# A change to a kernel

A Trainium2 kernel in raw Bass. Each change is traced through the code before it is run; then its result is given, and at the end why.

## The inputs

The reference program's inputs, by name, type and shape:

~~~text
x: float32 [8, 512, 256]
cond_8: float32 [8, 8]
L0_cond_skill_gate: float32 [8, 256, 1024]
L0_cond_skill_up: float32 [8, 256, 1024]
L0_cond_skill_down: float32 [8, 1024, 256]
L0_cond_shared_gate: float32 [256, 1024]
L0_cond_shared_up: float32 [256, 1024]
L0_cond_shared_down: float32 [1024, 256]
L1_cond_W_base: float32 [256, 256]
L1_cond_b_base: float32 [256]
L1_cond_As: float32 [8, 16, 256]
L1_cond_Bs: float32 [8, 256, 16]
~~~

## The kernel

This version passes the check below. Parts that the changes do not touch are left out, as marked.

~~~python
from contextlib import ExitStack
import concourse.bass as bass
from concourse import mybir
ALU = mybir.AluOpType
ACT = mybir.ActivationFunctionType
AX_X = mybir.AxisListType.X
F32 = mybir.dt.float32
F32R = mybir.dt.float32r
U32 = mybir.dt.uint32
P = 128
TOP_K = 2
MOE_SCALE = 1.0 / 12
LORA_SCALE = 32.0 / 16
GATE, UP = 0, 1
S2, S3, S4, S1, A11, A22, A12 = range(7)
B11, B21, B22, T1, T2, T3, T4 = range(7)
A21, B12 = S1, T1
BLOCKS_A = [[A11, A12], [A21, A22]]
BLOCKS_B = [[B11, B12], [B21, B22]]
PRODUCTS = [(0, A11, B11, True), (2, S1, T1, True), (3, S3, T3, True), (1, S2, T2, True),
            (0, A12, B21, False), (2, S4, B22, False), (3, A22, T4, False)]
NP = len(PRODUCTS)
BANKS = [0, 2, 3, 1]
def cond_resid_kernel(nc, x, cond, skill_gate, skill_up, skill_down, shared_gate, shared_up,
                      shared_down, w_base, b_base, lora_a, lora_b, out):
    B, S, H = x.shape
    E, _, I = skill_gate.shape
    R = lora_a.shape[1]
    HC = H // P
    IC = I // P
    PAIRS = IC // 2
    PW = 2 * P
    TT = S // P
    K = TOP_K * IC
    Q = B // 2
    NU = Q * PAIRS
    assert HC == 2 and TT == 4 and E * R == P and H == 256 and S == 512 and E == 8
    assert PAIRS == 4 and Q == 4
    L1_STEP = 5
    CONST_STEP = 3
    BW_STEP = 5
# ... lines 42 to 48 stand in the diff
    SEVEN = [1, 3, 5, 6, 7]
    FIRST_SEVEN = SEVEN[1:]
    WHOLE_FIRST = len(SEVEN) - len(FIRST_SEVEN)
    NS = len(SEVEN)
    HS = S // 2
    with ExitStack() as ctx:
        def sb(name, shape, dt=F32):
            return ctx.enter_context(nc.sbuf_tensor(name, shape, dt))
        def psum(name):
            return ctx.enter_context(nc.psum_tensor(name, [P, 512], F32))
        def sem(name):
            return ctx.enter_context(nc.semaphore(name))
        wide = sb("wide", [P, PAIRS, 2 * 2 * NP * P], F32R)
        sh_dn = sb("sh_dn", [P, 2 * PAIRS * 2 * H], F32R)
        xc = [sb(f"xc{n}", [P, 2 * NP * S], F32R) for n in range(2)]
        inner_s = [sb(f"inner_{n}", [P, 4, S], F32R) for n in ("hi", "lo")]
        raw01 = sb("raw01", [P, 2, 6 * PW])
        xbuf = sb("xbuf", [P, 12 * PW])
        post = sb("post", [P, 11 * S])
        stage = sb("stage", [P, 2, HC * S])
        b_t = sb("b_t", [P, H])
        w_id = sb("w_id", [P, HC * H])
        w_eff = sb("w_eff", [P, HC * H])
        bias = sb("bias", [P, H])
        bias_t = sb("bias_t", [P, HC])
        ident = sb("ident", [P, P])
        logits = sb("logits", [P, B, E])
        top = sb("top", [P, B, 8])
        top_e = sb("top_e", [P, B, 8], U32)
# ... lines 78 to 171 left out
        def ex_left(par, n_s, hl, part, n):
# ... lines 173 to 175 left out
            return ex_gu(hl, SEVEN[n_s] % PAIRS, part, c, p)
# ... lines 177 to 263 left out
        mul_done = sem("mul_done")
# ... lines 265 to 287 left out
        ex_s_made = sem("ex_s_made")
        ex_s_hi = sem("ex_s_hi")
        ex_s_split = sem("ex_s_split")
        gu_hi = sem("gu_hi")
        ex_t1_made = sem("ex_t1_made")
        ex_t_made = sem("ex_t_made")
        ex_t_hi = sem("ex_t_hi")
        ex_t_ready = sem("ex_t_ready")
        ident_zero = sem("ident_zero")
        ident_ready = sem("ident_ready")
        s1_made = sem("s1_made")
        s_made = sem("s_made")
        t_made = sem("t_made")
        v_done = sem("v_done")
        c22_done = sem("c22_done")
        x_rows = x.rearrange("b (p t) h -> b p t h", t=TT)
        out_rows = out.rearrange("b (p t) h -> b p t h", t=TT)
        sk_gate = skill_gate.rearrange("e (c p) i -> e p c i", p=P)
        sk_up = skill_up.rearrange("e (c p) i -> e p c i", p=P)
        sk_down = skill_down.rearrange("e (j c p) h -> e j p c h", p=P, c=2)
        FIRST = [0, 2, 1, 3]
        FIRST_DONE = [[0, 4, 1, 5], [2, 6, 3, 7]]
        def nth(u, t):
            return 4 * u + (FIRST[t] if u == 0 else t) + 1
        def blocks(u, part, t):
            return (FIRST_DONE[part][t] if u == 0 else 8 * u + 4 * part + t) + 1
        def matrix_no(u, part):
            return 2 * (u - PAIRS) + part
        def products(u, part, n):
            return 8 * PAIRS + NP * matrix_no(u, part) + n + 1
        def rights(q, n):
            return 4 if q == 0 else 4 + NP * (q - 1) + n
# ... lines 320 to 329 stand in the diff
            return sum(2 * pr < k for pr in sevens_of(first)) + (0 if first else b * NS - WHOLE_FIRST)
        def whole(b, k, first):
            now = k - 2 * sum(2 * pr < k for pr in sevens_of(first))
            return now if first else b * (K - 2 * NS) + 2 * WHOLE_FIRST + now
        def seven_no(b, n_s):
            return b * NS + n_s - WHOLE_FIRST
        block = ctx.enter_context(nc.Block())
        @block.sync
        def _(sp):
            sg = shared_gate.rearrange("(c p) i -> p c i", p=P)
            su = shared_up.rearrange("(c p) i -> p c i", p=P)
            sd = shared_down.rearrange("(j c p) h -> j p c h", p=P, c=2)
            def load_gate_up(j):
                cols = slice(j * PW, (j + 1) * PW)
                sp.dma_start(raw_part(j % 2, GATE), sg[:, :, cols]).then_inc(sh_landed[j], 16)
                sp.dma_start(raw_part(j % 2, UP), su[:, :, cols]).then_inc(sh_landed[j], 16)
            def load_down(j):
                sp.dma_start(raw_dn(j % 2).rearrange("p (c h) -> p c h", c=2), sd[j]).then_inc(dn_landed[j], 16)
            def load_routed(b, s, pairs):
                e = sp.value_load(top_e[0:1, b, s:s + 1], min_val=0, max_val=E - 1)
                gate = sk_gate[bass.ds(e, 1)].rearrange("e p c i -> (e p) c i")
                up = sk_up[bass.ds(e, 1)].rearrange("e p c i -> (e p) c i")
                down = sk_down[bass.ds(e, 1)].rearrange("e j p c h -> (e j) p c h")
                for j in pairs:
                    if s > 0:
                        sp.wait_ge(weights_ready, b * (TOP_K * PAIRS) + j + 1)
                    else:
                        sp.wait_ge(weights_ready, b * (TOP_K * PAIRS) - PAIRS + j + 1)
                    fill_slot(j, gate, up, down)
# ... lines 359 to 462 left out
            sp.wait_ge(ex_t_ready, 2)
# ... lines 464 to 531 left out
        def _(pool):
# ... lines 533 to 585 left out
            for u in range(NU):
# ... lines 587 to 593 left out
                if u == NU - 2:
                    pool.wait_ge(ex_t_ready, 1)
# ... lines 596 to 620 left out
            def sums_of_weights(b, n_s, b_first=False):
                s_, j = divmod(SEVEN[n_s], PAIRS)
                st = seven_no(b, n_s)
                pool.wait_ge(raw_landed[j], b * (48 * TOP_K) + 48 * (s_ + 1))
                if not (b_first and SEVEN[n_s] == FIRST_SEVEN[0]):
                    pool.wait_ge(ex_s_split, st)
                v = gu_of(raw[j]).rearrange("p g (c i) -> p g c i", c=HC)
                a11, a12 = v[:, :, 0, P:PW], v[:, :, 1, P:PW]
                a21, a22 = v[:, :, 0, 0:P], v[:, :, 1, 0:P]
                s1, s2, s3, s4 = (s_tmp[:, :, n, :] for n in (S1, S2, S3, S4))
                G.tensor_tensor(s1, a21, a22, ALU.add).then_inc(ex_s1_made, 1)
                G.tensor_tensor(s3, a11, a21, ALU.subtract)
                pool.wait_ge(ex_s1_made, 2 * st + 1)
                G.tensor_tensor(s2, s1, a11, ALU.subtract).then_inc(ex_s1_made, 1)
                pool.wait_ge(ex_s1_made, 2 * st + 2)
                G.tensor_tensor(s4, a12, s2, ALU.subtract).then_inc(ex_s_made, 1)
            def ex_c22(b, n_s):
                st = seven_no(b, n_s)
                pool.wait_ge(ex_v_done, st + 1)
                pool.wait_ge(ex_u1_done, st + 1)
                for part in (GATE, UP):
                    half = slice(part * HS, (part + 1) * HS)
                    last = G.tensor_tensor(ex_v[:, half], ex_v[:, half], ex_u1[:, half], ALU.add)
                last.then_inc(ex_c22_done, 1)
            def row(b, first, last):
                if first:
                    add_shared(Q - 1)
                    pool.wait_ge(sh_stored, 16 * B)
                    sums_of_weights(b, 1, True)
                else:
                    sums_of_weights(b, 1)
                    ex_c22(b, 0)
# ... lines 653 to 660 stand in the diff
                ex_c22(b, 4)
            row(0, True, False)
            with pool.Fori(1, B - 1) as i:
                row(i, False, False)
            row(B - 1, False, True)
        @block.tensor
        def _(pe):
            PASSES = [(0, 0), (0, 1), (1, 0)]
            def product(dst, left_, right_, start, stop, adds=False):
                for n, (a, b) in enumerate(PASSES):
                    last = pe.matmul(dst, left_[a], right_[b], start=start and n == 0,
                                     stop=stop and n == len(PASSES) - 1, skip_group_check=adds)
                return last
            def output(j, part, t, bank):
                for c in range(HC):
                    last = product(ring[bank][:], [left(j, hl, part, BLOCKS_A[t // 2][c]) for hl in range(2)],
                                   [right(0, hl, BLOCKS_B[c][t % 2]) for hl in range(2)], c == 0, c == HC - 1)
                last.then_inc(product_done, 1)
            def first_gate(r):
                for c in range(HC):
                    if r == 0:
                        pe.wait_ge(left_hi, c + 1)
                    pe.wait_ge(right_hi, 2 * r + c + 1)
                    for i, bank in ((0, 0), (1, 2)):
                        if r > 0 and c == 0:
                            pe.wait_ge(sh_gelu, i + 1)
                        pe.matmul(ring[bank][:], left(0, 0, GATE, BLOCKS_A[i][c]), right(0, 0, BLOCKS_B[c][r]),
                                  start=c == 0, stop=False)
                    if r == 0:
# ... lines 690 to 712 left out
            def outputs(u, part):
                for t in range(4):
# ... lines 715 to 718 left out
                    elif u == 1:
# ... lines 720 to 723 left out
            def matrix(u, part):
# ... lines 725 to 727 left out
                for n, (bank, a, b, opens) in enumerate(PRODUCTS):
# ... lines 729 to 735 left out
                    elif n in (1, 2):
# ... lines 737 to 740 left out
                    elif n == 3:
# ... lines 742 to 745 left out
                    elif n in (4, 5):
# ... lines 747 to 770 left out
                    last = pe.transpose(dst[:, t * P:(t + 1) * P], src[:, t, c * P:(c + 1) * P], ident[:])
                last.then_inc(turned, 1)
            pe.wait_ge(ident_ready, 1)
            for _ in range(13):
                pe.transpose(ring[3][:, 0:P], ident[:], ident[:])
            pe.wait_ge(x_landed[0], 16)
            for c in range(HC):
                turn(acc[0][c], x_nat, c)
            for _ in range(5):
                pe.transpose(ring[3][:, 0:P], ident[:], ident[:])
            first_unit()
            for u in range(1, NU):
                if u < PAIRS:
                    outputs(u, GATE)
                    shared_down_part(u - 1, 0)
                    outputs(u, UP)
                    shared_down_part(u - 1, 1)
                else:
                    matrix(u, GATE)
                    shared_down_part(u - 1, 0)
                    matrix(u, UP)
                    shared_down_part(u - 1, 1)
            def project(par, k, dst, part):
                j, p = k % IC // 2, k % 2
                for c in range(HC):
                    last = product(dst[:], [ex_gu(hl, j, part, c, p) for hl in range(2)],
                                   [x_cur(par, hl)[:, c * S:(c + 1) * S] for hl in range(2)],
                                   c == 0, c == HC - 1)
                return last
            def seven_products(b, par, k, n_s, first):
                st = seven_no(b, n_s)
                for n, (bank, a_, b_, opens) in enumerate(PRODUCTS):
                    if n == 1 and first:
                        pe.wait_ge(ex_t_ready, 1)
                    if n < 3 and k // 2 - 1 in sevens_of(first):
                        pe.wait_ge([ex_mul, ex_c_done, ex_c_done][n], [3 * st - 2, 2 * st - 1, 2 * st][n])
                    elif n == 0:
                        pe.wait_ge(gelu_done, whole(b, k - 1, first))
                    elif n == 1:
                        pe.wait_ge(mul_done, whole(b, k - 1, first))
                    elif n == 2:
                        pe.wait_ge(mul_done, whole(b, k, first))
                    elif n == 3:
                        pe.wait_ge(ex_copied, 2 * st + 1)
                    elif n in (4, 5):
                        pe.wait_ge(ex_copied, 2 * st + n - 3)
                    else:
                        pe.wait_ge(ex_v_done, st + 1)
                    for part in (GATE, UP):
                        last = product(ring[bank][:, part * HS:(part + 1) * HS],
                                       [ex_left(par, n_s, hl, part, a_) for hl in range(2)],
                                       [ex_right(par, hl, b_) for hl in range(2)],
                                       opens and part == GATE and n != 3, True, True)
                    last.then_inc(ex_product, 1)
            def down_chunk(k, first):
                return 1 - k % 2 if k // 2 in sevens_of(first) else k % 2
            def down(b, k, first):
                j, p = k % IC // 2, down_chunk(k, first)
                pe.wait_ge(inner_ready, b * K + k + 1)
                for m in range(HC):
                    last = product(ps_acc[m][:], [ex_dn(hl, j, p, m) for hl in range(2)],
                                   [v[:, k % 4, :] for v in inner_s], k == 0, k == K - 1)
                    if k == K - 1 and m < HC - 1:
                        last.then_inc(sum_done, 1)
                last.then_inc(down_done, 1)
            def fold(b):
# ... lines 837 to 849 left out
            def down_last():
                b = B - 1
                def one(m, k, hl_w, hl_x):
                    return pe.matmul(ps_acc[m][:], ex_dn(hl_w, k % IC // 2, down_chunk(k, False), m), inner_s[hl_x][:, k % 4, :],
                                     start=False, stop=k == K - 1 and (hl_w, hl_x) == (0, 1))
                for m in range(HC):
                    for k in (K - 2, K - 1):
                        pe.wait_ge(inner_hi, b * K + k + 1)
                        one(m, k, 0, 0)
                        one(m, k, 1, 0)
                        pe.wait_ge(inner_ready, b * K + k + 1)
# ... lines 861 to 897 left out
            def row(b, par, first, steps=range(K)):
                for k in steps:
# ... lines 900 to 905 left out
                    if k // 2 in sevens_of(first):
                        if k % 2 == 0:
                            seven_products(b, par, k, SEVEN.index(k // 2), first)
# ... lines 909 to 913 left out
                    behind_seven = k // 2 - 1 in sevens_of(first) or (k < 2 and not first)
                    st = seventh(b, k, first)
                    if behind_seven:
                        if k % 2 == 0:
                            pe.wait_ge(ex_mul, 3 * st - 2)
                    elif k >= 2:
                        pe.wait_ge(gelu_done, whole(b, k - 1, first))
                    elif k == 0:
# ... lines 922 to 925 left out
                    if behind_seven:
                        pe.wait_ge(ex_c_done, 2 * st - 1 + k % 2)
                    elif k >= 2:
# ... lines 929 to 937 left out
                    if k == 1 and not first:
                        down(b - 1, K - 2, False)
                        down(b - 1, K - 1, False)
                    if k == 2:
                        pe.wait_ge(acc0_out, 2 * Q)
                    if k >= 2 and k // 2 - 1 not in sevens_of(first):
                        down(b, k - 2, first)
                    elif k > 2 and k % 2 == 1:
# ... lines 946 to 958 left out
            with pe.Fori(0, (B - 2) // 2) as i:
                row(i * 2 + 1, 1, False, range(TURN_STEP, K))
                row(i * 2 + 2, 0, False)
                row(i * 2 + 3, 1, False, range(TURN_STEP))
            row(B - 1, 1, False, range(TURN_STEP, K))
# ... lines 964 to 966 left out
        def _(act):
# ... lines 968 to 974 left out
            def split_sums(j):
                act.wait_ge(s_made, j + 1)
                act.wait_ge(product_done, 8 * (j + 1))
                take_hi(lefts(j, 0, slice(0, 2), S2, S1 + 1), s_tmp).then_inc(left_hi, 1)
# ... lines 979 to 1079 left out
            split_sums(0)
            for u in range(1, NU):
# ... lines 1082 to 1129 left out
                if q == 0:
                    split_sums(u)
# ... lines 1132 to 1149 left out
            def split_sums_w(b, par, n_s, b_first):
                st = seven_no(b, n_s)
                act.wait_ge(ex_s_made, st + 1)
                if not b_first or SEVEN[n_s] > FIRST_SEVEN[1]:
                    act.wait_ge(ex_product, (st - 1) * NP)
                take_hi(sums_w(par, n_s, 0), s_tmp).then_inc(ex_s_hi, 1)
            def ex_copy_out(b, k, n_s, first):
                st = seven_no(b, n_s)
                if first and SEVEN[n_s] == FIRST_SEVEN[0]:
                    act.wait_ge(turned_w, 1)
                    act.wait_ge(a_ready, 1)
                elif SEVEN[n_s] == L1_STEP // 2 + 1:
                    act.wait_ge(o_ready, b * 2)
                for n, to, bank in ((0, ring[1][:], 0), (1, ex_v, 2)):
                    act.wait_ge(ex_product, st * NP + n + 1)
                    if n == 0:
                        if k // 2 - 1 in sevens_of(first):
                            act.wait_ge(ex_u1_done, st)
                        else:
                            act.wait_ge(gelu_done, whole(b, k, first))
                    else:
                        act.wait_ge(ex_mul, 3 * st)
                    nc.scalar.copy(to, ring[bank][:]).then_inc(ex_copied, 1)
            def ex_copy_u1(n_s, b):
                st = seven_no(b, n_s)
                act.wait_ge(ex_product, st * NP + 4)
                nc.scalar.copy(ex_u1, ring[1][:]).then_inc(ex_u1_done, 1)
            def ex_gelu_of(b, k, n_s, first):
                st = seven_no(b, n_s)
                act.wait_ge(ex_product, st * NP + 5)
                act.wait_ge(mul_done, whole(b, k, first))
                gelu_of(gelu[0][:, 0:HS], ring[0][:, 0:HS]).then_inc(ex_gelu, 1)
                act.wait_ge(ex_c_done, 2 * st + 1)
                gelu_of(gelu[0][:, HS:S], ex_c12[:, 0:HS]).then_inc(ex_gelu, 1)
                act.wait_ge(ex_c_done, 2 * st + 2)
                act.wait_ge(ex_c22_done, st + 1)
                gelu_of(gelu[1].rearrange("p (t n) -> p t n", t=2), ex_c2[:, :, 0:HS]).then_inc(ex_gelu, 1)
            def ex_inner_hi(b, k, n_s):
                st = seven_no(b, n_s)
                for i in range(2):
                    act.wait_ge(ex_mul, 3 * st + 2 + i)
# ... lines 1191 to 1197 stand in the diff
                    if pr >= 2 * PAIRS:
                        if not last:
                            split_routed(b + 1, 0, pr - 2 * PAIRS, seven, down_done, b * K + 2 * pr - 6)
                    elif pr >= PAIRS:
                        split_routed(b, 1, pr - PAIRS, seven, down_done, b * K + 2 * pr - 6)
                    elif first:
                        split_routed(b, 0, pr, seven, product_done, products(NU - PAIRS + pr, UP, NP - 1))
                    else:
                        split_routed(b, 0, pr, seven, down_done, b * K + 2 * pr - 6)
                def split_sums(n_s):
                    if n_s < NS:
                        split_sums_w(b, par, n_s, first)
                    elif not last:
                        split_sums_w(b + 1, 1 - par, n_s - NS, False)
                def fold_hi():
                    act.wait_ge(w_eff_done, b + 1)
                    take_hi(w_eff_s[0], w_eff[:]).then_inc(w_eff_hi, 1)
                for k in range(K):
                    if k // 2 in sevens_of(first):
                        if k % 2 == 0:
                            n_s = SEVEN.index(k // 2)
                            if k // 2 - 1 in sevens_of(first):
                                ex_inner_hi(b, k - 2, n_s - 1)
# ... lines 1221 to 1232 stand in the diff
                    act.wait_ge(gate_done, whole(b, k, first) + 1)
                    if k < 2 and first:
                        act.wait_ge(sh_mul, 4 * (NU - 1) + k + 1)
                    elif k // 2 - 1 in sevens_of(first) or k < 2:
                        act.wait_ge(ex_mul, 3 * seventh(b, k, first))
                    else:
                        act.wait_ge(mul_done, whole(b, k - 1, first))
# ... lines 1240 to 1247 stand in the diff
                        if not first:
                            act.wait_ge(fold_done, b)
                        nc.scalar.activation(bw_s[0], b_t[:], ACT.Identity, scale=coef_now[:, par, TOP_K:TOP_K + 1])\
                            .then_inc(bw_hi, 1)
                    act.wait_ge(mul_done, whole(b, k, first) + 1)
                    if k >= 4 or not first:
                        act.wait_ge(down_done, b * K + k - 3)
                    else:
                        act.wait_ge(sh_down_done, 2 * NU - 1 + k // 2)
                    take_hi(inner_s[0][:, k % 4, :], inner[k % 2]).then_inc(inner_hi, 1)
                    if k == 1 and not first:
# ... lines 1259 to 1264 stand in the diff
                        act.wait_ge(layer1_landed, 6 * 16)
                        act.wait_ge(product_done, products(NU - 1, UP, NP - 1))
                        act.wait_ge(rights_stored, 32 * (Q - 1))
                        take_hi(a_s[0], a_nat).then_inc(a_hi, 1)
                    if k == X_STEP and not last:
                        act.wait_ge(xf_landed, b * 16 + 16)
                        if first:
                            act.wait_ge(sums_stored, 16)
                            take_hi(x_cur(1, 0), xf).then_inc(x_hi, 1)
                        else:
                            act.wait_ge(ex_product, (b * NS - WHOLE_FIRST) * NP)
                            take_hi(x_cur(1 - par, 0)[:, HS:S], xf[:, HS:S]).then_inc(x_hi, 1)
            row(0, 0, True, False)
            with act.Fori(0, (B - 2) // 2) as i:
                row(i * 2 + 1, 1, False, False)
                row(i * 2 + 2, 0, False, False)
            row(B - 1, 1, False, True)
            for n, (c, cols) in enumerate(LAST_PARTS):
                act.wait_ge(x1_done, (B - 1) * 2 + n + 1)
                take_hi(x1_s[0][:, c, cols], x1[:, c * S:(c + 1) * S][:, cols]).then_inc(x1_hi, 1)
        @block.vector
        def _(dve):
            V = nc.vector
            def take_lo(dst, src, hi):
                return V.tensor_tensor(dst, src, hi.bitcast(F32), ALU.subtract)
            def split_left(j):
                dve.wait_ge(left_hi, LEFT_BLOCKS[j])
                take_lo(lefts(j, 1, slice(0, 2), S1, A12 + 1), raw4(j), lefts(j, 0, slice(0, 2), S1, A12 + 1))\
                    .then_inc(left_ready, 1)
            def split_sums(j):
                dve.wait_ge(left_hi, LEFT_SUMS[j])
                take_lo(lefts(j, 1, slice(0, 2), S2, S1 + 1), s_tmp, lefts(j, 0, slice(0, 2), S2, S1 + 1))\
                    .then_inc(left_ready, 1)
            def split_shared_down(j):
                dve.wait_ge(sh_dn_hi, j + 1)
                take_lo(shared_down_pair(1, j), raw_dn(j % 2), shared_down_pair(0, j)).then_inc(sh_dn_ready, 1)
            def split_right(qn, n, src, done):
                dve.wait_ge(right_hi, done)
                if qn > 0 and n in (B11, B21, B22):
                    take_lo(both(right(qn, 1, n)), src, both(right(qn, 0, n))).then_inc(right_ready, 1)
                else:
                    take_lo(right(qn, 1, n), src, right(qn, 0, n)).then_inc(right_ready, 1)
            def turn_x(qn, r):
                dve.wait_ge(x_landed[r], 16 + 128 * qn)
                if qn > 1:
                    dve.wait_ge(right_hi, rights(qn - 1, NP))
                    dve.wait_ge(right_ready, rights(qn - 1, NP))
                dve.wait_ge(xt_stored[r], 32 * qn)
                blk = x_blk1 if qn == 1 and r == 1 else x_blk
                for c in range(HC):
                    V.transpose(xt(r, c), blk[:, c, :]).then_inc(xt_in, 1)
            def split_sums_x(to, b):
                dve.wait_ge(ex_t_hi, b + 1)
                take_lo(to[1], t_tmp, to[0]).then_inc(ex_t_ready, 1)
# ... lines 1319 to 1324 stand in the diff
            def mul_block(u, t, bank):
                dve.wait_ge(sh_gelu, nth(u, t))
                dve.wait_ge(product_done, blocks(u, UP, t))
                if u > 0:
                    dve.wait_ge(sh_inner_hi, 4 * (u - 1) + t + 1)
                V.tensor_tensor(i_t[t], g_t[t], ring[bank][:], ALU.mult).then_inc(sh_mul, 1)
            def sums(u, part):
                m = matrix_no(u, part)
                dve.wait_ge(product_done, products(u, part, 2))
                dve.wait_ge(copied, 2 * m + 2)
                V.tensor_tensor(v57, ring[3][:], v57, ALU.add).then_inc(v_done, 1)
                dve.wait_ge(product_done, products(u, part, 3))
                V.tensor_tensor(u1, ring[1][:], u1, ALU.add).then_inc(u1_done, 1)
            def off_diagonals(u, part):
                m = matrix_no(u, part)
                dve.wait_ge(u1_done, m + 1)
                for n in range(2):
                    to = (g_t if part == GATE else i_t)[1 + n]
                    dve.wait_ge(product_done, products(u, part, 5 + n))
                    if part == UP:
                        dve.wait_ge(sh_inner_hi, 4 * (u - 1) + 2 + n)
                    V.tensor_tensor(to, ring[2 + n][:], u1, ALU.add).then_inc(c_done, 1)
            def shared_mul(u, t):
                dve.wait_ge(sh_gelu, 4 * u + t + 1)
                m = matrix_no(u, UP)
                if t == 0:
                    dve.wait_ge(product_done, products(u, UP, 4))
                    dve.wait_ge(sh_inner_hi, 4 * (u - 1) + 1)
                    V.tensor_tensor(i_t[0], g_t[0], ring[0][:], ALU.mult).then_inc(sh_mul, 1)
# ... lines 1354 to 1426 left out
            split_sums(0)
            for u in range(1, NU):
# ... lines 1429 to 1431 left out
                if q > 0:
                    sums(u, GATE)
# ... lines 1434 to 1451 left out
                if u == PAIRS:
                    split_sums(PAIRS - 1)
# ... lines 1454 to 1468 left out
                if q > 0:
                    sums(u, UP)
# ... lines 1471 to 1477 left out
                else:
# ... lines 1479 to 1484 left out
                    if u < PAIRS - 1:
                        split_sums(u)
# ... lines 1487 to 1504 left out
            def layer1_sum(b):
                dve.wait_ge(base_landed, b * 16 + 16)
                for m in range(HC):
                    if m < HC - 1:
                        dve.wait_ge(sum_done, b + 1)
                    else:
                        dve.wait_ge(down_done, b * K + K)
                    V.tensor_tensor(x1[:, m * S:(m + 1) * S], ps_acc[m][:], base[:, m * S:(m + 1) * S],
                                    ALU.add).then_inc(x1_done, 1)
            def layer1_lo(b):
                dve.wait_ge(x1_hi, b * 2 + 2)
                take_lo(x1_s[1], x1.rearrange("p (c s) -> p c s", c=HC), x1_s[0]).then_inc(x1_ready, 1)
            def fold_lo(b):
                dve.wait_ge(w_eff_hi, b + 1)
                take_lo(w_eff_s[1], w_eff[:], w_eff_s[0]).then_inc(w_eff_ready, 1)
            def turn_output(b):
                dve.wait_ge(out_landed, b * 128)
                dve.wait_ge(o_t_done, b * 2 + 2)
                V.transpose(stage[:, 0, :], post[:, 0:2 * S]).then_inc(o_ready, 2)
            def split_sums_w(b, par, n_s):
                dve.wait_ge(ex_s_hi, seven_no(b, n_s) + 1)
                take_lo(sums_w(par, n_s, 1), s_tmp, sums_w(par, n_s, 0)).then_inc(ex_s_split, 1)
            def ex_inner(par, s, to, g, up):
                V.scalar_tensor_tensor(out=to, in0=g, scalar=coef_now[:, par, s:s + 1], in1=up,
                                       op0=ALU.mult, op1=ALU.mult).then_inc(ex_mul, 1)
            def inner_rest(b, k):
                dve.wait_ge(inner_hi, b * K + k + 2)
                at = slice(k % 4, k % 4 + 2)
                take_lo(inner_s[1][:, at, :], inner_both, inner_s[0][:, at, :]).then_inc(inner_ready, 2)
# ... lines 1534 to 1540 stand in the diff
                    inner_rest_of(b, k - 2, 0)
                dve.wait_ge(ex_product, st * NP + 3)
                dve.wait_ge(ex_copied, 2 * st + 2)
# ... lines 1544 to 1551 stand in the diff
                dve.wait_ge(ex_product, st * NP + 6)
                dve.wait_ge(ex_u1_done, st + 1)
                V.tensor_tensor(ex_c12, ring[2][:], ex_u1, ALU.add).then_inc(ex_c_done, 1)
                dve.wait_ge(ex_product, st * NP + 7)
                V.tensor_tensor(ex_c21, ring[3][:], ex_u1, ALU.add).then_inc(ex_c_done, 1)
                dve.wait_ge(ex_gelu, 3 * st + 2)
                dve.wait_ge(ex_c_done, 2 * st + 1)
                ex_inner(par, s, inner[0][:, HS:S], gelu[0][:, HS:S], ex_c12[:, HS:S])
                dve.wait_ge(ex_gelu, 3 * st + 3)
                dve.wait_ge(ex_c_done, 2 * st + 2)
                dve.wait_ge(ex_mul, 3 * st + 2)
# ... lines 1563 to 1569 stand in the diff
                        split_routed(b, pr // PAIRS, pr % PAIRS, pr in sevens_of(first))
                    elif not last:
                        split_routed(b + 1, 0, pr - 2 * PAIRS, pr - 2 * PAIRS in SEVEN)
                def split_sums(n_s):
                    if n_s < NS:
                        split_sums_w(b, par, n_s)
                    elif not last:
                        split_sums_w(b + 1, 1 - par, n_s - NS)
                def fold_sum():
                    dve.wait_ge(fold_done, b + 1)
                    dve.wait_ge(w_id_done, HC)
                    V.tensor_tensor(w_eff[:], ps_misc[0][:], w_id[:], ALU.add).then_inc(w_eff_done, 1)
                def rest_of_x():
                    dve.wait_ge(x_hi, b + 2)
                    cols = slice(0, 2 * S) if first else slice(HS, S)
                    take_lo(x_cur(1 - par, 1)[:, cols], xf[:, cols], x_cur(1 - par, 0)[:, cols]).then_inc(x_ready, 1)
                for k in range(K):
# ... lines 1587 to 1602 stand in the diff
                    dve.wait_ge(gelu_done, whole(b, k, first) + 1)
                    dve.wait_ge(up_done, whole(b, k, first) + 1)
                    if k % 2 == 0 and not (k == 0 and first):
                        dve.wait_ge(inner_ready, b * K + k)
                    if k == 0:
                        if first:
                            dve.wait_ge(coef_done, 2)
                            V.tensor_copy(coef_now[:, 0, :], coef[:, 0, :]).then_inc(coef_ready, 1)
                        dve.wait_ge(coef_ready, b + 1)
                    if first and k < 2:
                        dve.wait_ge(sh_inner_hi, 4 * (NU - 1) + k + 1)
                    V.scalar_tensor_tensor(out=inner[k % 2], in0=gelu[k % 2], scalar=coef_now[:, par, s:s + 1],
                                           in1=ring[2 + k % 2][:], op0=ALU.mult, op1=ALU.mult)\
                        .then_inc(mul_done, 1)
                    if k == 1 and not first:
# ... lines 1618 to 1625 stand in the diff
                                               in1=bw_s[0].bitcast(F32), op0=ALU.mult, op1=ALU.subtract)\
                            .then_inc(bw_ready, 1)
                    if k == X1_LO_STEP and not first:
                        layer1_lo(b - 1)
                    if k % 2 == 1 and (k // 2 + 1 not in sevens_of(first) or (last and k + 3 == K)):
                        inner_rest(b, k - 1)
                    if k == L1_STEP and not first:
                        turn_output(b - 1)
                    if first and k == 1:
                        acc1_to_stage(Q - 1)
                    if k == CONST_STEP and first:
                        layer1_constants()
                    if k == X_STEP and not last:
                        rest_of_x()
                    if k == W_EFF_STEP:
                        fold_sum()
                    if k == COEF_STEP and not last:
                        V.tensor_copy(coef_now[:, 1 - par, :], coef[:, b + 1, :]).then_inc(coef_ready, 1)
            def last_lo(n):
                c, cols = LAST_PARTS[n]
                dve.wait_ge(x1_hi, (B - 1) * 2 + n + 1)
                take_lo(x1_s[1][:, c, cols], x1[:, c * S:(c + 1) * S][:, cols], x1_s[0][:, c, cols])\
                    .then_inc(x1_ready, 1)
            row(0, 0, True, False)
            with dve.Fori(0, (B - 2) // 2) as i:
                row(i * 2 + 1, 1, False, False)
                row(i * 2 + 2, 0, False, False)
            row(B - 1, 1, False, True)
            dve.wait_ge(base_landed, B * 16)
            for c in range(HC):
                if c == 0:
                    dve.wait_ge(sum_done, B)
                else:
                    dve.wait_ge(down_done, B * K)
# ... lines 1660 to 1691 left out
~~~

## The check

Each version is built for the chip and then run in the instruction-level simulator with its race detector on. The run must end, and the outputs must be finite and agree with the reference within bounds. A version can fail by a data race, a semaphore race, a deadlock, NaN or inf, wrong values, a read of memory that it has not written, or a refusal by the build. The simulator fills memory that was never written with NaN and refuses most reads of bytes that still belong to an earlier tile.

## Change 1, to the kernel above

~~~diff
--- before.py
+++ after.py
@@ -42,7 +42,7 @@
     COEF_STEP = 9
     FOLD_STEP = 8
     W_EFF_STEP = 9
-    W_EFF_LO_STEP = 10
+    W_EFF_LO_STEP = 2
     X_STEP = 8
     X1_LO_STEP = 4
     TURN_STEP = 7
@@ -320,10 +320,9 @@
         LEFT_BLOCKS = [3, 4, 6, 8]
         LEFT_SUMS = [5, 7, 9, 10]
         LAST_PARTS = [(c, slice(h * S // 2, (h + 1) * S // 2)) for c in range(2) for h in range(2)]
-        SPLIT_FIRST = {0: 2, 4: 3, 5: 4, 8: 5, 9: 6, 12: 7, 14: 8}
-        SPLIT_LATER = {0: 1, 2: 2, 4: 3, 5: 4, 8: 5, 9: 6, 12: 7, 14: 8}
-        SUMS_FIRST = {4: 1, 6: 2, 9: 3, 12: 4}
-        SUMS_LATER = {0: 0, 4: 1, 6: 2, 9: 3, 12: 4}
+        SPLIT_AT = {0: 2, 4: 3, 5: 4, 6: 5, 9: 6, 10: 7, 12: 8, 14: 9}
+        SUMS_FIRST = {4: 1, 8: 2, 9: 3, 12: 4}
+        SUMS_LATER = {0: 0, 4: 1, 8: 2, 9: 3, 12: 4}
         def sevens_of(first):
             return FIRST_SEVEN if first else SEVEN
         def seventh(b, k, first):
@@ -653,8 +652,8 @@
                 sums_of_weights(b, 2)
                 ex_c22(b, 1)
                 sums_of_weights(b, 3)
+                sums_of_weights(b, 4)
                 ex_c22(b, 2)
-                sums_of_weights(b, 4)
                 ex_c22(b, 3)
                 if not last:
                     sums_of_weights(b + 1, 0)
@@ -1191,7 +1190,6 @@
                     act.wait_ge(down_done, b * K + k + i - 3)
                     take_hi(inner_s[0][:, k % 4 + i, :], inner[i]).then_inc(inner_hi, 1)
             def row(b, par, first, last):
-                split_at = SPLIT_FIRST if first else SPLIT_LATER
                 sums_at = SUMS_FIRST if first else SUMS_LATER
                 def split_pair(pr):
                     seven = pr % (2 * PAIRS) in sevens_of(first and pr < 2 * PAIRS)
@@ -1221,12 +1219,10 @@
                             ex_copy_out(b, k, n_s, first)
                             if k in sums_at:
                                 split_sums(sums_at[k])
-                            if k in split_at:
-                                split_pair(split_at[k])
-                            if k == W_EFF_LO_STEP:
-                                fold_hi()
                             ex_copy_u1(n_s, b)
                             ex_gelu_of(b, k, n_s, first)
+                            if k in SPLIT_AT:
+                                split_pair(SPLIT_AT[k])
                             if k // 2 + 1 not in sevens_of(first):
                                 ex_inner_hi(b, k, n_s)
                         continue
@@ -1240,8 +1236,8 @@
                     gelu_of(gelu[k % 2], ring[k % 2][:]).then_inc(gelu_done, 1)
                     if k in sums_at:
                         split_sums(sums_at[k])
-                    if k in split_at:
-                        split_pair(split_at[k])
+                    if k in SPLIT_AT:
+                        split_pair(SPLIT_AT[k])
                     if k == (BW_STEP if first else 0):
                         act.wait_ge(b_t_done, 1)
                         act.wait_ge(coef_ready, b + 1)
@@ -1259,6 +1255,8 @@
                         layer1_hi(b - 1)
                     if k == L1_STEP and not first:
                         add_bias(b - 1)
+                    if k == W_EFF_STEP:
+                        fold_hi()
                     if first and k == 1:
                         acc0_to_stage(Q - 1)
                     if first and k == CONST_STEP:
@@ -1319,6 +1317,7 @@
             def split_routed(b, s, j, seven):
                 dve.wait_ge(weights_hi, b * (TOP_K * PAIRS) + PAIRS * s + j + 1)
                 if seven:
+                    dve.wait_ge(ex_s_made, seven_no(b, SEVEN.index(s * PAIRS + j)) + 1)
                     take_lo(but_a21(ex_all(1, j)), but_a21(raw[j]), but_a21(ex_all(0, j))).then_inc(weights_ready, 1)
                 else:
                     take_lo(ex_all(1, j), raw[j], ex_all(0, j)).then_inc(weights_ready, 1)
@@ -1534,7 +1533,7 @@
             def inner_rest_of(b, k, i):
                 dve.wait_ge(inner_hi, b * K + k + i + 1)
                 take_lo(inner_s[1][:, k % 4 + i, :], inner[i], inner_s[0][:, k % 4 + i, :]).then_inc(inner_ready, 1)
-            def ex_seven(b, par, k, n_s, behind_seven, ends):
+            def ex_seven(b, par, k, n_s, behind_seven, sums):
                 st = seven_no(b, n_s)
                 s = k // IC
                 if behind_seven:
@@ -1544,8 +1543,10 @@
                 V.tensor_tensor(ex_v, ring[3][:], ex_v, ALU.add).then_inc(ex_v_done, 1)
                 if behind_seven:
                     inner_rest_of(b, k - 2, 1)
-                elif not ends:
+                else:
                     inner_rest(b, k - 2)
+                if sums is not None:
+                    split_sums_w(b, par, sums)
                 dve.wait_ge(ex_gelu, 3 * st + 1)
                 dve.wait_ge(inner_ready, b * K + k)
                 ex_inner(par, s, inner[0][:, 0:HS], gelu[0][:, 0:HS], ring[0][:, HS:S])
@@ -1563,7 +1564,6 @@
                 ex_inner(par, s, inner[1].rearrange("p (t n) -> p t n", t=2),
                          gelu[1].rearrange("p (t n) -> p t n", t=2), ex_c2[:, :, HS:S])
             def row(b, par, first, last):
-                split_at = SPLIT_FIRST if first else SPLIT_LATER
                 sums_at = SUMS_FIRST if first else SUMS_LATER
                 def split_pair(pr):
                     if pr < 2 * PAIRS:
@@ -1587,16 +1587,16 @@
                     s = k // IC
                     if k // 2 in sevens_of(first):
                         if k % 2 == 0:
-                            ex_seven(b, par, k, SEVEN.index(k // 2), k // 2 - 1 in sevens_of(first), last and k + 2 == K)
-                            if k == W_EFF_LO_STEP:
-                                fold_lo(b)
-                            if k in sums_at:
-                                split_sums(sums_at[k])
-                            if k in split_at and not (last and k + 2 == K):
-                                split_pair(split_at[k])
+                            ex_seven(b, par, k, SEVEN.index(k // 2), k // 2 - 1 in sevens_of(first),
+                                     sums_at.get(k))
+                            if k == W_EFF_LO_STEP and not first:
+                                fold_lo(b - 1)
+                            if k in SPLIT_AT and not (last and k + 2 == K):
+                                split_pair(SPLIT_AT[k])
                             if last and k + 2 == K:
                                 inner_rest_of(b, k, 0)
                                 inner_rest_of(b, k, 1)
+                                fold_lo(b)
                             elif k // 2 + 1 not in sevens_of(first):
                                 inner_rest(b, k)
                         continue
@@ -1618,8 +1618,8 @@
                         layer1_sum(b - 1)
                     if k in sums_at:
                         split_sums(sums_at[k])
-                    if k in split_at:
-                        split_pair(split_at[k])
+                    if k in SPLIT_AT:
+                        split_pair(SPLIT_AT[k])
                     if k == (BW_STEP if first else 0):
                         dve.wait_ge(bw_hi, b + 1)
                         V.scalar_tensor_tensor(out=bw_s[1], in0=b_t[:], scalar=coef_now[:, par, TOP_K:TOP_K + 1],
~~~

### Trace

1. The hunks, in order:
   - `W_EFF_LO_STEP` goes from 10 to 2.
   - `SPLIT_FIRST/LATER` become one `SPLIT_AT`, which adds entry 14:9. Sum 2 moves from k=6 to k=8.
   - Pool issues `sums_of_weights(b, 4)` before `ex_c22(b, 2)`.
   - ScalarE splits the pair after `ex_gelu_of`, and `fold_hi` moves to plain step `W_EFF_STEP` = 9.
   - The VectorE `split_routed` gains a wait on `ex_s_made` for seven-product pairs.
   - `ex_seven` takes `sums` in place of `ends` and splits them in the middle.
   - `fold_lo(b - 1)` runs at k=2 of the next row, and `fold_lo(b)` at the end of the last row.

2. Constants. PAIRS=4, IC=8, K=16, NS=5. Seven-product steps are k=2,6,10,12,14 for later rows and 6,10,12,14 for the first. `seven_no(b,n)` = 5b+n-1.

3. Is every pair split exactly once and in order? Row 0 does pairs 2,3,4,5,6,7,8,9 at k=0,4,5,6,9,10,12,14. Pairs 8 and 9 are pairs 0 and 1 of row 1. Row 1 starts with pair 2 at k=0. Pair 1 used to be split at k=0 of its own row and has moved to k=14 of the row before. In the last row, ScalarE returns without work for 8 and 9, VectorE's `split_pair(8)` falls through `elif not last`, and 14 is skipped. Row 0 had pairs 0 and 1 before its first step under the old `SPLIT_FIRST` too. The counts of `weights_hi` and `weights_ready` stay 8 per row and agree.

4. Is a weight slot overwritten while TensorE reads it? Pair 9 goes to slot 1, last used by pair 5 (k=10,11). The wait is `b * K + 2 * pr - 6` = 16b+12, which is down 11 complete. Pair 8 waits for 16b+10 (k=8,9), pair 7 for 16b+8 (k=6,7), pair 5 for 16b+4 (k=2,3). Each is the slot's last user. The low half is written after `weights_hi`. Covered.

5. Can those waits, now met sooner, block? At k=6 ScalarE wants down_done 16b+4. `ex_inner_hi(b, 6)` in the same step wants 16b+3 and 16b+4, so the same progress was already needed there. At k=10, 16b+8 needs `inner_ready` for k=6,7, given at the end of VectorE step 6. At k=12, 16b+10 needs k=8,9, given by `inner_rest(b, 8)` inside `ex_seven` at 10. At k=14, 16b+12 needs k=10,11, given by the two `inner_rest_of` inside `ex_seven` at 12. ScalarE reaches each wait after `ex_gelu_of`, when all seven products of that step are issued. The exact TensorE position of some downs is left out, but none of their printed inputs comes from after the wait.

6. Raw reuse. Pairs 5, 7 and 9 are now split before ScalarE and VectorE split their sums. Can SP refill `raw[j]` while Pool still reads it? SP waits on `weights_ready`. VectorE increments that after `ex_s_made >= seven_no + 1`. That increment sits on s4, which follows s1 and s2 by semaphore waits and follows s3 in Pool order. The same core serves the same partitions in s3 and s4, and completion joins all cores. The wait also puts Pool's `raw_landed` wait before any refill increment. `SEVEN.index(s * PAIRS + j)` is 0 for pair 9 with b+1, giving seven_no(b+1,0). The new wait closes both the data and the semaphore question.

7. Does the new wait deadlock? Take b=1.
   - Pair 5 at k=6 wants ex_s_made 5+2-1+1=7. Pool's `sums_of_weights(b, 2)` needs ex_s_split 6, from VectorE k=4, and pair 5 landed, whose load waits on pair 1's split. It precedes `ex_c22(b, 1)`, which step 6 already needs.
   - Pair 7 at k=10 wants 9. Sum 4 needs ex_s_split 8, from sum 3 at k=9, and pair 7 landed, whose load waits on pair 3 (k=4). Sum 3 needs sum 2's split at k=8.
   - Pair 9 at k=14 wants 10. `sums_of_weights(b + 1, 0)` needs ex_s_split 9, from sum 4 at k=12, and its load waits on pair 5 (k=6). Pool had to finish this before `ex_c22(b, 4)` in the old order as well.
   - First row: pair 3 at k=4 wants 1. Sum 1 has no split wait, and its store wait needs VectorE step 1, which is earlier.

8. Pool now holds `ex_c22(b, 2)` behind sum 4. Step 10 needs that c22, and sum 4 needs only k=9 and k=4 events. No cycle in printed lines; the SP order between loads is left out.

9. Mid-step sums. Only k=12 is both a seven step and in `sums_at`, with value 4 < NS. VectorE waits `ex_s_hi`. ScalarE gives it after `ex_copy_out`, whose inputs are products 1 and 2, `ex_u1_done` and `ex_mul` 3*st of the previous step. `ex_inner_hi(b, 10)` comes before that on ScalarE, so VectorE's preceding `inner_rest_of` waits are also met. ScalarE's sum wait is ex_product (st-1)*7, products through seven 2, as before. The next reader is step 14. Closes.

10. `ends` removal. It was true only at last k=14, where `behind_seven` is true, so the elif was never decided by it.

11. The fold. `fold_sum` writes `w_eff` at VectorE k=9, and ScalarE `fold_hi` at k=9 waits w_eff_done b+1. VectorE needs nothing from ScalarE placed after `fold_hi` to get there: gelu, sums, weights and inner precede it. `fold_lo(b - 1)` at k=2 waits w_eff_hi b, already reached, and precedes the next `fold_sum` on VectorE. ScalarE's next overwrite of `w_eff_s[0]` waits w_eff_done b+1, after that read. Rows 1..B-1 fold 0..B-2 and the last folds B-1, so every row has one.

12. Does TensorE want `w_eff_s[1]` before k=2? `layer1_lo` makes x1_ready only at k=4, so the full output product is later. In the last row, x1 of B-1 comes after all downs, hence after k=14's work. The exact `w_eff_ready` wait is left out. Overwrite of `w_eff_s[0]` at k=9 comes after ScalarE `add_bias(b - 1)` at k=5, which consumes the output; its wait is left out.

13. The riskiest access is SP's refill of `raw[1]`, `raw[3]` against Pool's reads. It is closed by `dve.wait_ge(ex_s_made, ...)`. The deferred `fold_lo` rests on left-out TensorE waits, but its place precedes x1_ready. No fault follows from the printed lines, so the forecast is a pass.

Verdict before the run: it passes the check (chance of passing: 83 in 100).

### Result

The version failed with a data race.

~~~text
RaceCondition: Single-core race (core 0)
READ(xc1) without proper synchronization with prior op WRITE(xc1) which is Activation instruction #265, but this READ is only synchronized with Activation instructions through #264.
Prior Instruction I-5832 : ACT TensorCopy wait:S[ex_s_made]>=2 out=[dt.float32r@xc1_set+2048:[[7168, 128], [1, 1024]]] in=[dt.float32@stage_set+1024:[[2048, 128], [1, 1024]]]  update:S[ex_s_hi]++1
Current Instruction I-3193 :  PE Matmult wait:S[mul_done]>=7 out=[dt.float32@ps_ring2_set:[[512, 128], [1, 256]]] in=[dt.float32r@xc0_set+4096:[[7168, 128], [1, 256]], dt.float32r@xc1_set+2432:[[7168, 128], [1, 128]]] start_tensor_calc=True stop_tensor_calc=False tile_size=(128, 128) tile_position=(0, 0) 
~~~

## Trying a fix

The ACT copy waits for `ex_s_made` >= 2 and increments `ex_s_hi`: `split_sums_w` for st 1, row 0's sum 2. The PE read waits for `mul_done` >= 7, which is `whole(0, 9, True)`: product 1 (bank 2, S1) of `seven_products` at k=10. The seventh multiply precedes VectorE's sum split at k=8, so nothing orders the read. Before, sum 2 was split at 6 and pair 5 at 8; likely a left-out TensorE wait on `weights_ready` covered both. `SPLIT_AT` and the new `SUMS_FIRST` put pair 5 at 6, its sum at 8. Sums 4 and 0 now also follow pairs 7 and 9. TensorE needs `ex_s_split` >= st + 1 before product 1. Both halves are then ready. A wait there serves every row and keeps the new schedule.

~~~diff
--- before.py
+++ after.py
@@ -800,4 +800,6 @@
                 st = seven_no(b, n_s)
                 for n, (bank, a_, b_, opens) in enumerate(PRODUCTS):
+                    if n == 1:
+                        pe.wait_ge(ex_s_split, st + 1)
                     if n == 1 and first:
                         pe.wait_ge(ex_t_ready, 1)
~~~

VectorE's increment follows its wait on `ex_s_hi`, so the new wait orders both halves of the sums before S1 and before the later S3, S2 and S4. Sums 0, 2, 3 and 4 are split in steps 0, 8, 9 and 12, before steps 2, 10, 12 and 14 read them, and need no product from behind the wait. The next increment follows the counted one. What remains open is a hidden fault in the deferred `fold_lo` or the left-out TensorE lines. Chance of passing: 77 in 100.

The patched version passed the check.

The run confirms that the added wait closes the race and deadlocks nothing; it was not run on a chip. It cures the fault and takes back none of the change. For sum 4 the wait adds nothing, since `ex_c_done` at `2 * st - 1` already comes after that split. The first try took the TensorE wait on `weights_ready` from left-out lines, as it says. The deferred `fold_lo` passed along, but no run tested that hunk alone.

## Why change 1 failed

A read on TensorE is ordered after a VectorE or ScalarE write only by a semaphore value given after that write. In `seven_products` no wait named `ex_s_split` or `ex_s_hi`, so the sums were covered by order inside VectorE: before the change the multiply of k=8 came after the split of sum 2. The n == 2 wait still reaches past it, to the multiply of k=9. A chip would be exposed too: the Trainium skill's architecture page says engines run in parallel and synchronize only through semaphores.

The trace in hindsight. Step 6 came to the place and passed it: "Pairs 5, 7 and 9 are now split before ScalarE and VectorE split their sums." It asked only about SP refilling `raw[j]`, never what the old order had given TensorE. No step tested sum 2 or sum 0 against the n == 1 branch `pe.wait_ge(mul_done, whole(b, k - 1, first))`. Step 13 then took SP's refill for the riskiest access and said "No fault follows from the printed lines", though the printed n == 1 wait no longer reaches the split of sum 2.

Step 9 closed sum 4 with "The next reader is step 14", naming no wait. The wait exists: n == 1 there needs `ex_c_done` at `2 * st - 1`, and `ex_seven` now splits the sums before that increment.

Sum 0 in later rows likely had the same fault, which no run showed. Pair 1 is split at k=14 of the previous row, sum 0 at k=0 after the multiply, and the n == 1 wait at k=2 reaches only that multiply. The wait in the patched version covers it too.

To carry over. When a change reorders two producers on one engine, such as a pair's split and its sums' split, list each consumer on other engines and work out which semaphore value now proves each buffer written. A wait on the producer that moved earlier, or on a step that the other producer moved behind, no longer covers the other.
